# A change to a kernel

A Trainium2 kernel in raw Bass. Each change is traced through the code before it is run; then its result is given, and at the end why.

## The inputs

From the reference program:

~~~python
kernel_name = 'mk_perceiver_d1_seqx_r2_d1a2cd'
~~~

The reference program's inputs, by name, type and shape:

~~~text
x: float32 [8, 128, 512]
ctx_1024: float32 [8, 2048, 512]
L0_xattn_Wq: float32 [512, 512]
L0_xattn_Wk: float32 [512, 512]
L0_xattn_Wv: float32 [512, 512]
L0_xattn_Wo: float32 [512, 512]
L0_attn_key: float32 [1024, 2, 512]
L0_attn_value: float32 [1024, 2, 512]
L0_attn_in_w: float32 [1536, 512]
L0_attn_in_b: float32 [1536]
L0_attn_out_w: float32 [512, 512]
L0_attn_out_b: float32 [512]
L0_ffn_router_w: float32 [8, 512]
L0_ffn_w1: float32 [8, 512, 2048]
L0_ffn_w2: float32 [8, 2048, 512]
~~~

## The kernel

This version passes the check below. Parts that the changes do not touch are left out, as marked.

~~~python
import concourse.bass as bass
from concourse import mybir
from contextlib import ExitStack
from math import sqrt
f32 = mybir.dt.float32
f16 = mybir.dt.float16
i32 = mybir.dt.int32
u32 = mybir.dt.uint32
ALU = mybir.AluOpType
ACT = mybir.ActivationFunctionType
AX = mybir.AxisListType
P = 128
B, T, D = 8, 128, 512
S = 2048
H, HD = 16, 32
EC = D // P
GH = P // HD
G = H // GH
KB = S // 512
KC = S // P
UNITS = 8
# ... lines 22 to 28 left out
def mm_terms(hi_l, lo_l, hi_r, lo_r):
    return ((hi_l, hi_r), (lo_l, hi_r), (hi_l, lo_r))
class Steps:
    def __init__(self, eng, sem, base=0):
        self.eng, self.sem, self.base, self.n = eng, sem, base, 0
# ... lines 34 to 38 left out
def wait_each(eng, *waits):
    for _, value in waits:
        if not isinstance(value, int):
            eng.compute_val(value)
    for sem, value in waits:
        eng.wait_ge(sem, value)
def cross_attention(nc, x, ctxT, wqT, wkT, wvT, woT, wiT, qoT, weights_q, wmax, wscale, x1, ident, ident16, ones, ones16):
    with ExitStack() as c:
        def sb(name, shape, dt):
            return c.enter_context(nc.sbuf_tensor(name, shape, dt))
        def sem(name):
            return c.enter_context(nc.semaphore(name))
        stage = sb("stage", [P, 2, 2, 512], f32)
        ctx_hi = sb("ctx_hi", [P, KB, EC, 512], f16)
        ctx_lo = sb("ctx_lo", [P, KB, EC, 512], f16)
        w_hi = sb("w_hi", [P, 3, EC, D], f16)
        w_lo = sb("w_lo", [P, 3, EC, D], f16)
# ... lines 56 to 94 left out
        stage_in = [sem(f"stage_in{i}") for i in range(2)]
        stage_hi = sem("stage_hi")
        stage_lo = sem("stage_lo")
# ... lines 98 to 103 left out
        xt_split_lo = sem("xt_split_lo")
        q_ready = sem("q_ready")
        q_split_hi = sem("q_split_hi")
        q_split_lo = sem("q_split_lo")
        qs_in = sem("qs_in")
        proj_ready = sem("proj_ready")
        proj_act = sem("proj_act")
        k_low = sem("k_low")
        ks_in = [sem(f"ks_in{i}") for i in range(2)]
        m_ready = sem("m_ready")
        m_read = sem("m_read")
        diag_ready = sem("diag_ready")
        row_ready = sem("row_ready")
        row_set = sem("row_set")
# ... lines 118 to 123 stand in the diff
        ot_ready = sem("ot_ready")
        o_ready = sem("o_ready")
        x1_ready = sem("x1_ready")
        v_step = sem("v_step")
        wq_in = [sem(f"wq_in{i}") for i in range(2)]
        wq_seen = sem("wq_seen")
        wq_step = sem("wq_step")
        wmax_ready, wmax_moved = sem("wmax_ready"), sem("wmax_moved")
        wq_scaled = sem("wq_scaled")
        wq_round, wq_int = sem("wq_round"), sem("wq_int")
        wq_out = [sem(f"wq_out{i}") for i in range(2)]
        ctx_v = ctxT.rearrange("b (c p) s -> b p c s", p=P)
        W_ORDER = (2, 1, 0)
        w_stage = [probs[:, 0:2, :], probs[:, 2:4, :], v_sb[:, 1, 0:8, :]]
        w_stage = [w.rearrange("p a n -> p (a n)").rearrange("p (c d) -> p c d", c=EC) for w in w_stage]
        USES = ([("k", 0, i) for i in range(KB)] + [("v", 1, i) for i in (0, 1, 2)]
                + [("k", 1, i) for i in range(KB)] + [("v", 1, 3)]
                + [("k", 2, i) for i in range(KB)] + [("v", 1, i) for i in (4, 5)]
                + [("k", 3, i) for i in range(KB)] + [("v", 1, i) for i in (6, 7)] + [("v", 0, i) for i in range(8)])
        FILL = {0: [(1, i) for i in (6, 7)], 1: [(1, i) for i in range(8, 12)],
                2: [(1, i) for i in range(12, 16)], 3: [(0, i) for i in range(10, 16)]}
        def weight_piece(n):
            third, e = n // EC, n % EC
            src = wiT[:, 512 * third:512 * third + 512] if third < 3 else qoT
            return src[P * e:P * e + P, :]
        def use_k(b, g, kb):
            return 8 + 32 * b + USES.index(("k", g, kb))
        def use_v(b, half, n):
            at = USES.index(("v", half, n))
# ... lines 153 to 163 stand in the diff
            n = 2 * b + (g - 1) // 2 + 1 if g else 2 * b
            eng.wait_ge(ks_in[(g - 1) % 2], 192 * n)
        with nc.Block() as block:
            @block.sync
            def _(sp):
                def load_w(i):
                    w = (wqT, wkT, wvT)[W_ORDER[i]].rearrange("(c p) d -> p c d", p=P)
                    sp.dma_start(w_stage[i], w).then_inc(w_in[i], 16)
                def load_ctx(b, s):
                    n = 8 * b + s
# ... lines 174 to 180 stand in the diff
                    waits = [(q_split_hi, b + 1), (q_split_lo, b + 1)]
                    if not first_batch(b):
                        waits.append((s_ready, 32 * b))
                    wait_each(sp, *waits)
                    for row, part in ((0, q_hi), (HD, q_hi), (2 * HD, q_lo)):
                        for j in range(GH):
                            sp.dma_start(qs[row:row + HD, j:H:GH, :], part[HD * j:HD * j + HD, :, :]).then_inc(qs_in, 16)
                def stack_k(b, g):
                    waits = [(proj_act, use_k(b, g, KB - 1) + 1), (k_low, 16 * b + 4 * g + KB)]
                    if g >= 2 or not first_batch(b):
                        waits.append((s_ready, 8 * (4 * b + g - 1)))
                    wait_each(sp, *waits)
                    for row, part in ((0, k_hi), (HD, k_lo), (2 * HD, k_hi)):
                        for j in range(GH):
                            sp.dma_start(ks[row:row + HD, g % 2, j, :], part[HD * j:HD * j + HD, :]).then_inc(ks_in[g % 2], 16)
# ... lines 196 to 199 left out
                sp.dma_start(x1[:, :, :], x.rearrange("b p d -> p b d")).then_inc(x_in, 16)
# ... lines 201 to 203 left out
                sp.dma_start(wo[:, :, :], woT.rearrange("(c p) d -> p c d", p=P)).then_inc(wo_in, 16)
# ... lines 205 to 217 left out
                with sp.Fori(1, B - 1) as b:
# ... lines 219 to 221 left out
            def _(gp):
# ... lines 223 to 242 left out
                def body(b, last):
                    for g in range(G):
                        e = 32 * b + UNITS * g
                        if first_batch(b):
# ... lines 247 to 252 left out
                        if first_batch(b):
# ... lines 254 to 257 left out
                        if first_batch(b):
# ... lines 259 to 276 left out
            def _(act):
                def split_w(i):
                    act.wait_ge(w_in[i], 16)
                    act.activation(w_hi[:, W_ORDER[i]], w_stage[i], ACT.Copy, scale=WSCALE).then_inc(w_hi_ready, 1)
                def split_ctx(b, s):
                    act.wait_ge(stage_in[s % 2], 16 * (4 * b + s // 2 + 1))
                    if not first_batch(b):
                        used = use_k(b - 1, 3, s // 2) if s < 6 else use_v(b - 1, 1, 7)
                        act.wait_ge(proj_ready, used + 1)
                    act.activation(ctx_hi[:, s // 2, 2 * (s % 2):2 * (s % 2) + 2, :], stage[:, s % 2], ACT.Copy).then_inc(stage_hi, 1)
                def copy_v(b, half, n):
                    act.wait_ge(proj_ready, use_v(b, half, n) + 1)
                    if not first_batch(b):
                        act.wait_ge(pv_done, 32 * b if half else 32 * b - 16)
                    elif n == 0 and half == 1:
                        act.wait_ge(w_lo_ready, 3)
                    act.activation(v_sb[:, half, 2 * n:2 * n + 2, :],
                                   proj[bank(USES.index(("v", half, n)))][:, :].rearrange("p (c d) -> p c d", c=2),
                                   ACT.Copy, scale=1.0 / WSCALE).then_inc(proj_act, 1)
                def split_k(b, g, kb):
                    act.wait_ge(proj_ready, use_k(b, g, kb) + 1)
                    if kb == 0:
                        wait_k_stacked(act, b, g)
                    act.activation(k_hi[:, 512 * kb:512 * kb + 512], proj[bank(USES.index(("k", g, kb)))][:, :], ACT.Copy,
                                   scale=1.0 / WSCALE).then_inc(proj_act, 1)
# ... lines 302 to 305 left out
                def exp(b, g, u):
                    e = 32 * b + UNITS * g + u
                    act.wait_ge(s_ready, e + 1)
                    if not (first_batch(b) and g == 0 and u < 4):
# ... lines 310 to 319 left out
                def split_q(b):
                    act.wait_ge(q_ready, b + 1)
                    if not first_batch(b):
# ... lines 323 to 326 left out
                split_ctx(0, 0)
                split_ctx(0, 1)
                copy_v(0, 0, 0)
                split_w(1)
                split_ctx(0, 2)
                split_ctx(0, 3)
# ... lines 333 to 336 left out
                split_ctx(0, 4)
                split_ctx(0, 5)
                copy_v(0, 0, 2)
                copy_v(0, 0, 3)
                split_ctx(0, 6)
                split_ctx(0, 7)
# ... lines 343 to 346 left out
                def body(b, last):
                    for kb in range(KB):
                        split_k(b, 0, kb)
                    for n in range(3):
                        copy_v(b, 1, n)
                    for g in range(G):
                        if g < 3:
                            for kb in range(KB):
                                split_k(b, g + 1, kb)
                        elif not last:
                            for n in range(5):
                                if n < 4:
                                    split_ctx(b + 1, 4 + n)
                                copy_v(b + 1, 0, n)
                        if g == 2 and not last:
                            split_ctx(b + 1, 0)
                            split_ctx(b + 1, 1)
                        set_row(b, g)
# ... lines 365 to 380 stand in the diff
                body(B - 1, True)
            @block.vector
            def _(dve):
                steps = Steps(dve, v_step)
                def split_w(i):
# ... lines 386 to 393 stand in the diff
                    dve.wait_ge(proj_act, use_k(b, g, kb) + 1)
                    dve.scalar_tensor_tensor(k_lo[:, 512 * kb:512 * kb + 512], proj[bank(USES.index(("k", g, kb)))][:, :], 1.0 / WSCALE,
                                             k_hi[:, 512 * kb:512 * kb + 512], ALU.mult, ALU.subtract).then_inc(k_low, 1)
                def normalise(b):
                    if not (isinstance(b, int) and b == 0):
                        dve.wait_ge(xt_ready, b)
                    dve.tensor_scalar(xn[:, :], x1[:, bass.ds(b, 1), :].rearrange("p a d -> p (a d)"),
                                      mv[:, bass.ds(b, 1), 0], rs[:, bass.ds(b, 1)],
                                      ALU.subtract, ALU.mult).then_inc(xn_ready, 1)
                def split_xt(b):
                    dve.wait_ge(xt_split_hi, b + 1)
                    dve.tensor_tensor(xt_lo[:, :, :], misc[:, :].rearrange("p (c t) -> p c t", c=EC), xt_hi[:, :, :],
                                      ALU.subtract).then_inc(xt_split_lo, 1)
                def split_q(b):
# ... lines 408 to 410 left out
                def maximum(b, g, u):
                    dve.wait_ge(m_ready, 32 * b + UNITS * g + u + 1)
                    dve.reduce_max(mx[:, u // 2, u % 2:u % 2 + 1], sc[u % 2][:, :], AX.X).then_inc(m_read, 1)
                def maxima_to_diag(b, g, steps):
                    dve.wait_ge(m_read, 32 * b + UNITS * g + UNITS)
# ... lines 416 to 422 left out
                def add_probs(b, g, part):
                    e = 32 * b + UNITS * g
# ... lines 425 to 441 left out
                split_ctx(0, 0)
                split_ctx(0, 1)
                split_w(1)
                split_ctx(0, 2)
                split_ctx(0, 3)
# ... lines 447 to 459 left out
                for s in range(4, 8):
                    split_ctx(0, s)
# ... lines 462 to 468 left out
                def body(b, last):
                    first = first_batch(b)
# ... lines 471 to 479 left out
                    for g in range(G):
                        for u in range(UNITS):
# ... lines 482 to 484 left out
                            if g == 3 and not last and u % 2 == 0:
                                split_ctx(b + 1, 4 + u // 2)
# ... lines 487 to 492 left out
                        if g == 2 and not last:
                            split_ctx(b + 1, 0)
                            split_ctx(b + 1, 1)
                        for part in range(4):
# ... lines 497 to 499 left out
                            if not last:
# ... lines 501 to 504 left out
                                if g == 2 and part >= 2:
                                    split_ctx(b + 1, part)
# ... lines 507 to 520 left out
                weight_steps.did(dve.reduce_max(wscale[:, :], wq_all[:, :, :].rearrange("p q w -> p w q"), AX.X))
                weight_steps.wait()
                weight_steps.did(dve.tensor_scalar(wscale[:, :], wscale[:, :], 1.0 / QMAX, QFLOOR, ALU.mult, ALU.max))
                weight_steps.wait()
                dve.reciprocal(wq_inv[:, :], wscale[:, :]).then_inc(wq_scaled, 1)
                body(B - 1, True)
                finish_group(B - 1, 3, Steps(dve, v_step, LN_STEPS + PER * B - 1))
                add_x(B - 1)
            @block.tensor
            def _(pe):
                pe.wait_ge(rows_set, 1)
                def wait_bank(b, at):
                    pe.wait_ge(proj_act, 8 + 32 * b + at - 1)
                    before = at - 2
                    if before >= 0 or not first_batch(b):
# ... lines 536 to 546 stand in the diff
                            wait_bank(b - 1, at)
# ... lines 548 to 563 stand in the diff
                    at = USES.index(("k", g, kb))
                    if term == 0:
                        wait_bank(b, at)
                    w_part, x_part = mm_terms(w_hi, w_lo, ctx_hi, ctx_lo)[term]
                    for e in range(EC):
                        last = pe.matmul(proj[bank(at)][:, :], w_part[:, 1, e, P * g:P * g + P], x_part[:, kb, e, :],
                                         start=term == 0 and e == 0, stop=term == 2 and e == EC - 1)
                    if term == 2:
                        last.then_inc(proj_ready, 1)
                def scores_for_max(b, g, u):
                    w = 32 * b + UNITS * g + u
                    if u == 0:
                        pe.wait_ge(ks_in[g % 2], 192 * (2 * b + g // 2 + 1))
                    if g == 0 and u == 0:
                        pe.wait_ge(qs_in, 192 * (b + 1))
# ... lines 579 to 588 left out
                def maxima_to_row(b, g, last):
# ... lines 590 to 594 left out
                    elif first_batch(b):
# ... lines 596 to 600 left out
                def scores_transposed(b, g, u):
                    w = 32 * b + UNITS * g + u
                    if u == 0:
                        pe.wait_ge(row_set, 4 * b + g + 1)
                    if u >= 2:
                        pe.wait_ge(e_ready, w - 1)
                    else:
                        pe.wait_ge(m_read, 32 * b + UNITS * g + UNITS - 1 + u)
                    for i in range(2):
                        ck = 2 * u + i
                        for j in range(GH):
                            last = pe.matmul(sc[u % 2][:, 512 * i + P * j:512 * i + P * j + P],
                                             ks[0:QKM, g % 2, j, P * ck:P * ck + P], qs[0:QKM, 4 * g + j, :],
                                             start=True, stop=True)
                    last.then_inc(s_ready, 1)
                def times_v(b, g, u):
                    w = 32 * b + UNITS * g + u
                    pe.wait_ge(e_ready, w + 1)
                    if u == 0:
                        if not (isinstance(b, int) and b == 0 and g == 0):
                            pe.wait_ge(ot_ready, 4 * b + g)
                    if u == 0 and g % 2 == 0:
                        pe.wait_ge(proj_act, use_v(b, g // 2, 7) + 1)
                    for i in range(2):
                        ck = 2 * u + i
                        for j in range(GH):
                            at = (4 * g + j) % 8 * HD
                            last = pe.matmul(po[HD * j:HD * j + HD, 0:T], v_sb[:, g // 2, ck, at:at + HD],
                                             probs[:, u % 4, 512 * i + P * j:512 * i + P * j + P],
                                             start=ck == 0, stop=ck == KC - 1, tile_position=(0, HD * j))
                    last.then_inc(pv_done, 1)
                def denominators(b, g):
                    pe.wait_ge(sum_v, 16 * b + 4 * g + 4)
                    pe.wait_ge(sum_g, 8 * b + 2 * g + 2)
                    parts = [(acc, 512 * i) for acc in (acc_v, acc_g) for i in range(2)]
                    for n, (acc, at) in enumerate(parts):
                        for j in range(GH):
                            last = pe.matmul(po[HD * j:HD * j + HD, T:2 * T], ones[:, 0:HD],
                                             acc[:, at + P * j:at + P * j + P], start=n == 0,
                                             stop=n == len(parts) - 1, tile_position=(0, HD * j))
                    last.then_inc(group_done, 1)
# ... lines 642 to 648 left out
                def project_q(b):
                    pe.wait_ge(xt_split_lo, b + 1)
                    for g in range(G):
                        n_mm = 0
                        for w_part, x_part in mm_terms(w_hi, w_lo, xt_hi, xt_lo):
                            for e in range(EC):
                                last = pe.matmul(misc[:, P * g:P * g + P], w_part[:, 0, e, P * g:P * g + P],
                                                 x_part[:, e, :], start=n_mm == 0, stop=n_mm == 3 * EC - 1)
                                n_mm += 1
# ... lines 658 to 665 left out
                for piece in range(16):
                    project_v(0, 0, piece)
# ... lines 668 to 671 left out
                def body(b, last):
                    first = first_batch(b)
                    for piece in range(12):
                        project_k(b, 0, piece)
                        if piece == 5 and not first:
                            denominators(b - 1, 3)
                    for piece in range(6):
                        project_v(b, 1, piece)
                    if not first:
                        project_out(b - 1)
                    for g in range(G):
                        for u in range(UNITS):
                            scores_for_max(b, g, u)
                            if g < 3:
                                project_k(b, g + 1, u)
                            elif not last:
                                project_v(b + 1, 0, u)
                            if g and u == 3:
                                denominators(b, g - 1)
                        if g < 3:
                            for piece in range(UNITS, 12):
                                project_k(b, g + 1, piece)
                        elif not last:
                            for piece in (8, 9):
                                project_v(b + 1, 0, piece)
                        maxima_to_row(b, g, last)
# ... lines 698 to 705 stand in the diff
                                transpose_xn(b + 1)
                            if g == 2 and u == 5 and not last:
                                project_q(b + 1)
                body(0, False)
                with pe.Fori(1, B - 1) as b:
                    body(b, False)
                body(B - 1, True)
                denominators(B - 1, 3)
                project_out(B - 1)
def rsqrt_from_std(dve, steps, rs, std, var):
    steps.did(dve.reciprocal(rs[:, :], std[:, :]))
    steps.wait()
    steps.did(dve.tensor_tensor(std[:, :], rs[:, :], rs[:, :], ALU.mult))
    steps.wait()
# ... lines 720 to 734 left out
                gp.memset(ident[:, :], 0.0).then_inc(zeroed, 1)
                gp.wait_ge(zeroed, 1)
                gp.affine_select(out=ident[:, :], in_=ident[:, :], compare_op=ALU.not_equal, fill=1.0, base=0,
                                 pattern=[[-1, P]], channel_multiplier=1).then_inc(zeroed, 1)
                gp.wait_ge(zeroed, 2)
                gp.tensor_copy(ident16[:, :], ident[:, :]).then_inc(made, 1)
                gp.wait_ge(made, 3)
E_, F = 8, 2048
TOPK = 2
CAP = int(1.25 * B * T * TOPK / E_) + 1
FQ = F // 512
CT = -(-CAP // P)
NST = 4
ORDER = [("a", 0), ("a", 1), ("b", 0), ("a", 2), ("b", 1), ("a", 3), ("b", 2), ("b", 3)]
# ... lines 749 to 754 stand in the diff
    src = (w1 if kind == "a" else w2)[bass.ds(e, 1), :, :].rearrange("a r n -> (a r) n")
    if kind == "a":
        return src.rearrange("(c p) f -> p c f", p=P)[:, :, 512 * q:512 * q + 512]
    return src[512 * q:512 * q + 512, :].rearrange("(c p) h -> p c h", p=P)
def split_high(act, stage, stage_in, w_hi, stage_hi, e, s):
    act.wait_ge(stage_in[s % NST], 16 * (2 * e + s // NST + 1))
    act.activation(w_hi[:, s], stage[:, s % NST], ACT.Copy, scale=WSCALE).then_inc(stage_hi, 1)
def split_low(dve, stage, w_hi, w_lo, stage_hi, stage_lo, e, s):
    dve.wait_ge(stage_hi, 8 * e + s + 1)
    dve.scalar_tensor_tensor(w_lo[:, s], stage[:, s % NST], WSCALE, w_hi[:, s],
                             ALU.mult, ALU.subtract).then_inc(stage_lo, 1)
def quantised_self_attention(nc, weights_q, wscale, in_b, out_b, w1, w2, stage, stage_in, x1, ident, ident16):
    E3 = 3 * D
    PAIRS = B // 2
    HALF = B // 2
    with ExitStack() as c:
        def sb(name, shape, dt):
            return c.enter_context(nc.sbuf_tensor(name, shape, dt))
        def sem(name):
            return c.enter_context(nc.semaphore(name))
# ... lines 775 to 782 left out
        prod = stage[:, :, :, :].rearrange("p n c f -> p (n c f)").rearrange("p (i k d) -> p i k d", i=2, k=B)
# ... lines 784 to 824 left out
        with nc.Block() as block:
            @block.sync
            def _(sp):
                sp.dma_start(wi_q[:, :, :, :], weights_q[:, 0:3, :, :]).then_inc(wi_in, 16)
                sp.dma_start(bi[:, :], in_b.rearrange("(a d) -> a d", a=1).to_broadcast([P, E3])).then_inc(bias_in, 16)
                sp.dma_start(qo_q[:, :, :], weights_q[:, 3, :, :]).then_inc(wo_in, 16)
                sp.dma_start(bo[:, :], out_b.rearrange("(a d) -> a d", a=1).to_broadcast([P, D])).then_inc(bias_in, 16)
                sp.wait_ge(prod_summed, 2 * B)
                for s in range(NST):
                    sp.dma_start(stage[:, s], quarter(w1, w2, 0, s)).then_inc(stage_in[s], 16)
# ... lines 835 to 869 left out
            def _(act):
# ... lines 871 to 884 left out
                def exp(half):
                    act.wait_ge(diff_ready, half + 1)
                    s_half = scores[:, HALF * half:HALF * half + HALF]
# ... lines 888 to 908 left out
            def _(dve):
# ... lines 910 to 977 left out
                def softmax(half):
                    dve.wait_ge(sum_read, HALF * (half + 1))
                    s_q = scores[:, HALF * half:HALF * half + HALF]
                    s_h = s_q.rearrange("p q k h -> p q h k")
                    r = row[:, HALF * half:HALF * half + HALF, :]
# ... lines 983 to 985 left out
                    dve.wait_ge(exp_ready, half + 1)
# ... lines 987 to 1044 left out
            def _(pe):
# ... lines 1046 to 1061 left out
                for t in range(B):
# ... lines 1063 to 1067 left out
                    for n in range(3):
                        n_mm = 0
                        for x_part in (xt_hi, xt_lo):
                            for e in range(EC):
                                last = pe.matmul(px[t % 2][:, D * n:D * n + D], x_part[:, t % 2, e, :],
                                                 wi_q[:, n, e, :], start=n_mm == 0, stop=n_mm == 2 * EC - 1)
                                n_mm += 1
# ... lines 1075 to 1120 left out
def route(nc, rwT, w1, w2, stage, w_hi, w_lo, stage_in, stage_hi, stage_lo, x1, slot_i, gates, xbuf, ident):
    with ExitStack() as c:
        def sb(name, shape, dt):
            return c.enter_context(nc.sbuf_tensor(name, shape, dt))
        def sem(name):
            return c.enter_context(nc.semaphore(name))
# ... lines 1127 to 1145 left out
        before = sb("before", [P, B, E_], f16)
# ... lines 1147 to 1158 left out
        rw_in, zeroed, filled = sem("rw_in"), sem("zeroed3"), sem("filled")
        made = sem("made3")
        v_step = sem("v_step3")
        var_ready, std_ready = sem("var_ready3"), sem("std_ready3")
        xn_ready, xt_ready, xt_read, logit_ready = (sem(n) for n in ("xn_ready3", "xt_ready3", "xt_read3", "logit_ready"))
        before_ready = sem("before_ready")
        both_ready, rank_ready, gap_ready, exp_ready, send_ready, sent = (
            sem(n) for n in ("both_ready", "rank_ready", "gap_ready", "exp_ready3", "send_ready", "sent"))
        with nc.Block() as block:
            @block.sync
            def _(sp):
                sp.dma_start(rw[:, :, :], rwT.rearrange("(c p) e -> p c e", p=P)).then_inc(rw_in, 16)
                sp.wait_ge(zeroed, 1)
                rows = E_ * CAP
# ... lines 1173 to 1179 stand in the diff
            @block.gpsimd
            def _(gp):
                gp.memset(zeros[:, :], 0.0).then_inc(zeroed, 1)
                gp.memset(ones_sq[:, :], 1.0).then_inc(made, 1)
                gp.iota(expert_i[:, :], [[1, E_]], base=0, channel_multiplier=0).then_inc(made, 1)
                gp.wait_ge(made, 2)
                gp.affine_select(out=upper[:, :], in_=ones_sq[:, :], compare_op=ALU.is_gt, fill=0.0, base=0,
                                 pattern=[[1, P]], channel_multiplier=-1).then_inc(made, 1)
                gp.wait_ge(send_ready, 1)
                gp.wait_ge(filled, 16 * (-(-E_ * CAP // P)))
                for t in range(B):
                    for k in range(TOPK):
                        gp.indirect_dma_start(xbuf, bass.IndirectOffsetOnAxis(ap=send_i[:, k, t:t + 1], axis=0),
                                              xn3[:, t, :], None, bounds_check=E_ * CAP - 1, oob_is_err=False).then_inc(sent, 16)
# ... lines 1194 to 1199 stand in the diff
                    act.wait_ge(xt_ready, t + 1)
# ... lines 1201 to 1208 stand in the diff
                    split_high(act, stage, stage_in, w_hi, stage_hi, 0, s)
            @block.vector
            def _(dve):
                steps = Steps(dve, v_step)
                def do(instruction):
                    steps.did(instruction)
                    steps.wait()
                for t in range(B):
                    steps.did(dve.bn_stats(st[:, t, :], x1[:, t, :]))
                steps.wait()
                for t in range(B):
                    steps.did(dve.bn_aggr(mv[:, t, :], st[:, t, :]))
                steps.wait()
                dve.tensor_scalar(var[:, :], mv[:, :, 1], EPS, None, ALU.add).then_inc(var_ready, 1)
                dve.wait_ge(std_ready, 1)
                rsqrt_from_std(dve, steps, rs, std, var)
                for t in range(B):
                    dve.tensor_scalar(xn3[:, t, :], x1[:, t, :], mv[:, t, 0:1], rs[:, t:t + 1],
# ... lines 1227 to 1232 stand in the diff
                do(dve.tensor_copy(logits[:, :, :], pl[:, :].rearrange("p (t e) -> p t e", t=B)))
                for t in range(B):
                    steps.did(dve.max(top[:, t, :], logits[:, t, :]))
                steps.wait()
                for t in range(B):
                    steps.did(dve.max_index(top_i[:, t, :], top[:, t, :], logits[:, t, :]))
                dve.tensor_tensor(gap[:, :], top[:, :, 1], top[:, :, 0], ALU.subtract).then_inc(gap_ready, 1)
                steps.wait()
                do(dve.tensor_copy(chosen[:, :, :].rearrange("p k t -> p t k"), top_i[:, :, 0:TOPK]))
                for k in range(TOPK):
                    steps.did(dve.tensor_tensor(hot[:, k], chosen[:, k, :].unsqueeze(2).to_broadcast([P, B, E_]),
                                                expert_f[:, :].unsqueeze(1).to_broadcast([P, B, E_]), ALU.is_equal))
                steps.wait()
                dve.tensor_tensor(both[:, :, :], hot[:, 0], hot[:, 1], ALU.add).then_inc(both_ready, 1)
# ... lines 1247 to 1252 left out
                do(dve.tensor_scalar(gates[:, 0, :], e2[:, :], 1.0, None, ALU.add))
                do(dve.reciprocal(gates[:, 0, :], gates[:, 0, :]))
                do(dve.tensor_tensor(gates[:, 1, :], gates[:, 0, :], e2[:, :], ALU.mult))
                dve.wait_ge(rank_ready, 1)
                do(dve.tensor_copy(rank_e[:, :, :], pr[:, :].rearrange("p (t e) -> p t e", t=B)))
                for k in range(TOPK):
                    steps.did(dve.tensor_tensor(masked[:, k], hot[:, k], rank_e[:, :, :], ALU.mult))
                steps.wait()
                do(dve.tensor_reduce(rank[:, :, :], masked[:, :, :, :], AX.X, ALU.add))
                do(dve.tensor_scalar(keep[:, :, :], rank[:, :, :], float(CAP), None, ALU.is_lt))
                do(dve.tensor_scalar(slot[:, :, :], rank[:, :, :], float(CAP - 1), None, ALU.min))
                do(dve.scalar_tensor_tensor(slot[:, :, :], chosen[:, :, :], float(CAP), slot[:, :, :], ALU.mult, ALU.add))
                do(dve.tensor_scalar(send[:, :, :], keep[:, :, :], -DROPPED, DROPPED, ALU.mult, ALU.add))
                do(dve.tensor_tensor(send[:, :, :], send[:, :, :], slot[:, :, :], ALU.add))
# ... lines 1267 to 1273 stand in the diff
                pe.wait_ge(rw_in, 16)
                def transpose_xn(t):
                    pe.wait_ge(xn_ready, t + 1)
                    if t >= 2:
                        pe.wait_ge(xt_read, t - 1)
                    for e in range(EC):
                        last = pe.transpose(pt[t % 2][:, P * e:P * e + P], xn3[:, t, P * e:P * e + P], ident[:, :])
                    last.then_inc(xt_ready, 1)
                transpose_xn(0)
                for t in range(B):
                    if t + 1 < B:
                        transpose_xn(t + 1)
                    pe.wait_ge(xt_read, t + 1)
                    for e in range(EC):
# ... lines 1288 to 1295 left out
def experts(nc, w1, w2, stage, w_hi, w_lo, stage_in, stage_hi, stage_lo, xbuf, obuf, ident):
    with ExitStack() as c:
        def sb(name, shape, dt):
            return c.enter_context(nc.sbuf_tensor(name, shape, dt))
        def sem(name):
            return c.enter_context(nc.semaphore(name))
# ... lines 1302 to 1314 left out
        a_done = sem("a_done")
        h_step, h_ready = sem("h_step"), sem("h_ready")
        b_done = sem("b_done")
        o_ready, o_stored = sem("o_sb_ready"), sem("o_stored")
        def wait_used(eng, e, s):
            kind, q = ORDER[s]
            if kind == "a":
                eng.wait_ge(a_ready, 16 * (e - 1) + 4 * q + 4)
            else:
                eng.wait_ge(b_done, 4 * (e - 1) + q + 1)
        with nc.Block() as block:
            @block.sync
            def _(sp):
                def load(e, s):
                    if not isinstance(e, int):
# ... lines 1330 to 1336 stand in the diff
                        load(e, s)
            @block.gpsimd
            def _(gp):
                def load_x(e):
                    for i in range(CT):
                        row = e * CAP + P * i
                        gp.dma_start(xg[0:ROWS[i], i, :], xbuf[bass.ds(row, ROWS[i]), :]).then_inc(xg_in, 16)
                def store(e):
                    gp.wait_ge(o_ready, CT * e + CT)
                    for i in range(CT):
                        row = e * CAP + P * i
                        gp.dma_start(obuf[bass.ds(row, ROWS[i]), :], o_sb[0:ROWS[i], i, :]).then_inc(o_stored, 16)
                load_x(0)
                def body(e):
                    gp.wait_ge(xt_ready, EC * e + EC)
# ... lines 1352 to 1359 left out
            def _(act):
                def split(e, s):
                    if not (isinstance(e, int) and e == 0):
                        wait_used(act, e, s)
                    split_high(act, stage, stage_in, w_hi, stage_hi, e, s)
# ... lines 1365 to 1376 left out
                for s in range(EARLY, 7):
# ... lines 1378 to 1399 left out
            def _(dve):
                def split(e, s):
                    split_low(dve, stage, w_hi, w_lo, stage_hi, stage_lo, e, s)
# ... lines 1403 to 1423 left out
                for s in range(EARLY, 7):
# ... lines 1425 to 1447 left out
            def _(pe):
                def wait_split(e, s):
                    wait_each(pe, (stage_hi, 8 * e + s + 1), (stage_lo, 8 * e + s + 1))
# ... lines 1451 to 1462 left out
                def hidden(e, q):
# ... lines 1464 to 1467 left out
                    for f in range(4):
# ... lines 1469 to 1471 left out
                        n_mm = 0
                        for w_part, x_part in mm_terms(w_hi, w_lo, xt_hi, xt_lo):
                            for i in range(EC):
                                last = pe.matmul(ph[f % 2][:, 0:CAP], w_part[:, s, i, P * f:P * f + P], x_part[:, i, :],
                                                 start=n_mm == 0, stop=n_mm == 3 * EC - 1)
                                n_mm += 1
                        last.then_inc(a_ready, 1)
                def output(e, q, chunks):
# ... lines 1480 to 1484 left out
                    for f in chunks:
                        pe.wait_ge(h_ready, 16 * e + 4 * q + f + 1)
                        at = 4 * (q % 2) + f
                        for i in range(CT):
                            rows = slice(P * i, P * i + ROWS[i])
                            for n, (h_part, w_part) in enumerate(mm_terms(h_hi, h_lo, w_hi, w_lo)):
                                last = pe.matmul(po[i][0:ROWS[i], :], h_part[:, at, rows], w_part[:, s, f, :],
# ... lines 1492 to 1513 left out
def combine(nc, x1, slot_i, gates, obuf, out):
    with ExitStack() as c:
# ... lines 1516 to 1518 left out
        with nc.Block() as block:
# ... lines 1520 to 1535 left out
            def _(sp):
                for t in range(B):
                    sp.wait_ge(summed, t + 1)
                    sp.dma_start(out[t], x1[:, t, :]).then_inc(stored, 16)
                sp.wait_ge(stored, 16 * B)
def build_block(nc, x, ctxT, wqT, wkT, wvT, woT, wiT, in_b, qoT, out_b, rwT, w1, w2, out):
# ... lines 1542 to 1545 left out
    with ExitStack() as c:
        def sb(name, shape, dt):
            return c.enter_context(nc.sbuf_tensor(name, shape, dt))
# ... lines 1549 to 1558 left out
        stage_in = [c.enter_context(nc.semaphore(f"w_in{i}")) for i in range(NST)]
        stage_hi, stage_lo = (c.enter_context(nc.semaphore(n)) for n in ("w_hi_ready", "w_lo_ready"))
        with nc.sbuf_tensor("stage_w", [P, NST, EC, 512], f32) as stage:
            quantised_self_attention(nc, weights_q, wscale, in_b, out_b, w1, w2, stage, stage_in, x1, ident, ident16)
            with nc.sbuf_tensor("w_hi3", [P, 8, EC, 512], f16) as w_hi, nc.sbuf_tensor("w_lo3", [P, 8, EC, 512], f16) as w_lo:
                split = (stage, w_hi, w_lo, stage_in, stage_hi, stage_lo)
# ... lines 1565 to 1584 left out
~~~

## The check

Each version is built for the chip and then run in the instruction-level simulator with its race detector on. The run must end, and the outputs must be finite and agree with the reference within bounds. A version can fail by a data race, a semaphore race, a deadlock, NaN or inf, wrong values, a read of memory that it has not written, or a refusal by the build. The simulator fills memory that was never written with NaN and refuses most reads of bytes that still belong to an earlier tile.

## Change 1, to the kernel above

~~~diff
--- before.py
+++ after.py
@@ -118,6 +118,7 @@
         s_ready = sem("s_ready")
         e_ready = sem("e_ready")
         pv_done = sem("pv_done")
+        stage_hi_v = sem("stage_hi_v")
         sum_v = sem("sum_v")
         sum_g = sem("sum_g")
         group_done = sem("group_done")
@@ -153,11 +154,22 @@
             return 8 + 32 * b + at if half else 32 * b + at - 24
         def bank(use_in_body):
             return use_in_body % 2
+        DVE_HIGH = (2, 3)
+        def high_parts_done(b, s):
+            if first_batch(b):
+                return stage_hi, s + 1
+            if s in DVE_HIGH:
+                return stage_hi_v, 2 * (b - 1) + DVE_HIGH.index(s) + 1
+            return stage_hi, 8 + 6 * (b - 1) + (s if s > 3 else s + 2) - 1
         def first_batch(b):
             return isinstance(b, int) and b == 0
         def fill_after(g, unit, last):
             pieces = FILL[g] if not (last and g == 3) else []
-            return pieces[0:2] if unit < 0 else pieces[2 + unit:3 + unit]
+            thirds = [(half, piece, term) for half, piece in pieces for term in range(3)]
+            if unit < 0:
+                return thirds[0:3]
+            rest = thirds[3:]
+            return rest[unit * len(rest) // UNITS:(unit + 1) * len(rest) // UNITS] if unit < UNITS else []
         def wait_k_stacked(eng, b, g):
             if isinstance(b, int) and b == 0 and g == 0:
                 return
@@ -174,7 +186,7 @@
                     if not isinstance(b, int):
                         sp.compute_val(b * (D * S) * 4)
                     if not (first_batch(b) and s < 2):
-                        wait_each(sp, (stage_hi, n - 1), (stage_lo, n - 1))
+                        wait_each(sp, (stage_lo, n - 1))
                     src = ctx_v[bass.ds(b, 1), :, 2 * (s % 2):2 * (s % 2) + 2, 512 * (s // 2):512 * (s // 2) + 512]
                     sp.dma_start(stage[:, s % 2], src.rearrange("a p c s -> (a p) c s")).then_inc(stage_in[s % 2], 16)
                 def stack_q(b):
@@ -365,16 +377,14 @@
                         for u in range(-1, UNITS):
                             if u >= 0:
                                 exp(b, g, u)
-                            for half, piece in fill_after(g, u, last):
-                                if piece % 2:
+                            for half, piece, term in fill_after(g, u, last):
+                                if piece % 2 and term == 2:
                                     copy_v(b if half else b + 1, half, piece // 2)
                             if not last:
                                 if g == 2 and u == 3:
                                     split_xt(b + 1)
                                 if g == 2 and u == 6:
                                     split_q(b + 1)
-                                if g == 2 and u in (5, 7):
-                                    split_ctx(b + 1, 2 + (u == 7))
                 body(0, False)
                 with act.Fori(1, B - 1) as b:
                     body(b, False)
@@ -386,8 +396,14 @@
                     dve.wait_ge(w_hi_ready, i + 1)
                     dve.scalar_tensor_tensor(w_lo[:, W_ORDER[i]], w_stage[i], WSCALE, w_hi[:, W_ORDER[i]],
                                              ALU.mult, ALU.subtract).then_inc(w_lo_ready, 1)
+                def ctx_high(b, s):
+                    dve.wait_ge(stage_in[s % 2], 16 * (4 * b + s // 2 + 1))
+                    dve.wait_ge(proj_ready, use_k(b - 1, 3, s // 2) + 1)
+                    dve.tensor_copy(ctx_hi[:, s // 2, 2 * (s % 2):2 * (s % 2) + 2, :], stage[:, s % 2]).then_inc(stage_hi_v, 1)
                 def split_ctx(b, s):
-                    dve.wait_ge(stage_hi, 8 * b + s + 1)
+                    if s in DVE_HIGH and not first_batch(b):
+                        ctx_high(b, s)
+                    dve.wait_ge(*high_parts_done(b, s))
                     at = (slice(None), s // 2, slice(2 * (s % 2), 2 * (s % 2) + 2))
                     dve.tensor_tensor(ctx_lo[at], stage[:, s % 2], ctx_hi[at], ALU.subtract).then_inc(stage_lo, 1)
                 def split_k(b, g, kb):
@@ -536,11 +552,11 @@
                         kind, g, kb = USES[before]
                         if kind == "k":
                             pe.wait_ge(k_low, 16 * b + 4 * g + kb + 1 - (16 if before < 0 else 0))
-                def project_v(b, half, piece):
+                def project_v(b, half, piece, terms=range(3)):
                     n, c = piece // 2, piece % 2
                     at = USES.index(("v", half, n))
                     out = proj[bank(at)][:, 256 * c:256 * c + 256]
-                    if c == 0:
+                    if c == 0 and 0 in terms:
                         if half:
                             wait_bank(b, at)
                         elif not first_batch(b):
@@ -548,16 +564,15 @@
                         elif n >= 2:
                             pe.wait_ge(proj_act, n - 1)
                         if not half and n % 2 == 0:
-                            wait_each(pe, (stage_hi, 8 * b + n + 2), (stage_lo, 8 * b + n + 2))
+                            pe.wait_ge(stage_lo, 8 * b + n + 2)
                     kb, at = piece // 4, P * (piece % 4)
                     wv = slice(256 * half, 256 * half + 256)
-                    n_mm = 0
-                    for x_part, w_part in mm_terms(ctx_hi, ctx_lo, w_hi, w_lo):
+                    for term in terms:
+                        x_part, w_part = mm_terms(ctx_hi, ctx_lo, w_hi, w_lo)[term]
                         for e in range(EC):
                             last = pe.matmul(out, x_part[:, kb, e, at:at + P], w_part[:, 2, e, wv],
-                                             start=n_mm == 0, stop=n_mm == 3 * EC - 1)
-                            n_mm += 1
-                    if c == 1:
+                                             start=term == 0 and e == 0, stop=term == 2 and e == EC - 1)
+                    if c == 1 and 2 in terms:
                         last.then_inc(proj_ready, 1)
                 def project_k(b, g, piece):
                     kb, term = piece // 3, piece % 3
@@ -698,8 +713,8 @@
                         for u in range(-1, UNITS + 1):
                             if 0 <= u < UNITS:
                                 scores_transposed(b, g, u)
-                            for half, piece in fill_after(g, u, last):
-                                project_v(b if half else b + 1, half, piece)
+                            for half, piece, term in fill_after(g, u, last):
+                                project_v(b if half else b + 1, half, piece, (term,))
                             if u > 0:
                                 times_v(b, g, u - 1)
                             if g == 2 and u == 2 and not last:
@@ -749,6 +764,7 @@
 SLOT = {item: s for s, item in enumerate(ORDER)}
 ROWS = [min(P, CAP - P * i) for i in range(CT)]
 EARLY = 4
+LOADED = 2
 DROPPED = 4096.0
 def quarter(w1, w2, e, s):
     kind, q = ORDER[s]
@@ -1173,7 +1189,7 @@
                 for r in range(0, rows, P):
                     n = min(P, rows - r)
                     sp.dma_start(xbuf[r:r + n, :], zeros[0:n, :]).then_inc(filled, 16)
-                for s in range(NST, NST + EARLY):
+                for s in range(NST, NST + LOADED):
                     sp.wait_ge(stage_hi, s - NST + 1)
                     sp.wait_ge(stage_lo, s - NST + 1)
                     sp.dma_start(stage[:, s % NST], quarter(w1, w2, 0, s)).then_inc(stage_in[s % NST], 16)
@@ -1194,6 +1210,8 @@
                 gp.wait_ge(sent, 16 * B * TOPK)
             @block.scalar
             def _(act):
+                for s in range(2):
+                    split_high(act, stage, stage_in, w_hi, stage_hi, 0, s)
                 act.wait_ge(var_ready, 1)
                 act.activation(std[:, :], var[:, :], ACT.Sqrt).then_inc(std_ready, 1)
                 for t in range(B):
@@ -1201,8 +1219,6 @@
                     if t >= 2:
                         act.wait_ge(logit_ready, t - 1)
                     act.activation(xt[:, t % 2], pt[t % 2][:, :].rearrange("p (c t) -> p c t", c=EC), ACT.Copy).then_inc(xt_read, 1)
-                for s in range(2):
-                    split_high(act, stage, stage_in, w_hi, stage_hi, 0, s)
                 act.wait_ge(gap_ready, 1)
                 act.activation(e2[:, :], gap[:, :], ACT.Exp).then_inc(exp_ready, 1)
                 for s in range(2, EARLY):
@@ -1227,6 +1243,8 @@
                                       ALU.subtract, ALU.mult).then_inc(xn_ready, 1)
                 dve.wait_ge(xn_ready, B)
                 do(dve.tensor_tensor(x1[:, :, :], x1[:, :, :], xn3[:, :, :], ALU.add))
+                for s in range(2):
+                    split_low(dve, stage, w_hi, w_lo, stage_hi, stage_lo, 0, s)
                 dve.wait_ge(made, 3)
                 do(dve.tensor_copy(expert_f[:, :], expert_i[:, :]))
                 dve.wait_ge(logit_ready, B)
@@ -1267,7 +1285,7 @@
                 dve.tensor_copy(send_i[:, :, :], send[:, :, :]).then_inc(send_ready, 1)
                 dve.tensor_copy(slot_i[:, :, :], slot[:, :, :])
                 dve.tensor_tensor(gates[:, :, :], gates[:, :, :], keep[:, :, :], ALU.mult)
-                for s in range(EARLY):
+                for s in range(2, EARLY):
                     split_low(dve, stage, w_hi, w_lo, stage_hi, stage_lo, 0, s)
             @block.tensor
             def _(pe):
@@ -1330,7 +1348,7 @@
                         sp.compute_val(e * (D * F) * 4)
                     wait_each(sp, (stage_hi, 8 * e + s - NST + 1), (stage_lo, 8 * e + s - NST + 1))
                     sp.dma_start(stage[:, s % NST], quarter(w1, w2, e, s)).then_inc(stage_in[s % NST], 16)
-                for s in range(NST + EARLY, 8):
+                for s in range(NST + LOADED, 8):
                     load(0, s)
                 with sp.Fori(1, E_) as e:
                     for s in range(8):
~~~

### Trace

1. Hunks in order.
- New semaphore `stage_hi_v`.
- `high_parts_done` and `DVE_HIGH = (2, 3)` are added; `fill_after` now yields (half, piece, term) thirds, spread over units.
- SP `load_ctx` drops its `stage_hi` wait and keeps `stage_lo`.
- ACT `copy_v` fires on the third with `term == 2`; ACT's `split_ctx(b + 1, 2)` and `(…, 3)` are removed.
- DVE gains `ctx_high`, which writes `ctx_hi`; `split_ctx` waits through `high_parts_done`.
- PE `project_v` takes `terms`; its start/stop flags follow term and e; its wait is on `stage_lo` only.
- The PE fill loop calls it with `(term,)`.
- Route and experts: `LOADED = 2` replaces `EARLY` in the SP prefetch, ACT's high splits 0 and 1 move to the front, DVE's low splits 0 and 1 move forward, and the experts' loads start at `NST + LOADED`.

2. `high_parts_done` counts. ACT now increments `stage_hi` 8 times for batch 0, then 6 times per batch in the order s = 0, 1, 4, 5, 6, 7. For b = 1 the formula gives s=0: 8+0+2-1 = 9; s=1: 10; s=4: 8+4-1 = 11; s=7: 14. For b = 2, s=0: 15. These match the increments. `stage_hi_v` for b = 1 gives 1 and 2, for b = 7 it gives 13 and 14. The DVE order is 0, 1 (g == 2), then 2, 3 (`part >= 2`), then 4 to 7 at g == 3, so the counts are monotone.

3. Does the lone `stage_lo` wait in `load_ctx` let a DMA overwrite `stage` under ACT's read? `stage_lo` n-1 comes after the DVE `tensor_tensor` for load n-2, which itself waited for that slot's high part through `dve.wait_ge(*high_parts_done(b, s))`. ACT's read finished before that increment, so the chain orders it. The same chain covers PE's read of `ctx_hi` behind `stage_lo`.

4. Can `ctx_high` overwrite `ctx_hi[:, 1]` while PE reads it? Readers of kb = 1 in batch b-1 are `project_v` pieces 4 to 7 and `project_k(…, kb=1)`. Half 1 pieces 6 and 7 are filled at g=0, and half 0 pieces 4 to 7 precede the batch. `dve.wait_ge(proj_ready, use_k(b - 1, 3, s // 2) + 1)` names `project_k(b-1, 3, 1)`, issued on PE during g=2, after all of them, and matmuls complete in program order. That is ordered. The copy is f32 to f16 within SBUF, and the following wait on `stage_hi_v` covers the read-after-write on DVE.

5. PSUM groups in `project_v`: c=0 and c=1 share one bank in columns 0:256 and 256:512. Thirds run piece by piece, so the c=0 group is complete before c=1's start clears the bank's bits. Work interleaved between thirds goes to `sc`, `po` and `misc`, not the `proj` tensors. The split sums stay correct.

6. Where do the thirds now land? For g=0, pieces 6 and 7 give 6 thirds: three at unit -1, then `rest` of 3. Slices `unit*3//8` place them at units 2, 5 and 7. ACT's `copy_v(b, 1, 3)` moves to u=7. The next consumer of that bank is `project_k(b, 2, 1)` at g=1, with at=13, waiting for use 11; ACT reaches that copy at the end of g=0. No cycle there.

7. For g=1, pieces 8 to 11 give 12 thirds: three at -1, then 9 over 8 units, finishing at unit 7. PE's piece 10 waits through `wait_bank` for the use two earlier, a k use already split. Nothing in g=1 needs v of half 1, because `times_v` reads `v_sb[:, g // 2]` with g // 2 = 0.

8. For g=2, `FILL[2]` is pieces 12 to 15 of half 1. Who needs them, and when? `times_v` has:
`if u == 0 and g % 2 == 0: pe.wait_ge(proj_act, use_v(b, g // 2, 7) + 1)`.
At g=2 that is `use_v(b, 1, 7)`. Position of ("v", 1, 7) in `USES`: 4 + 3 + 4 + 1 + 4 + 2 + 4 = 22 for n=6, so 23 for n=7. The value is 8 + 32b + 23 + 1 = 32b + 32. For b = 0 the threshold is 32.

9. How high is `proj_act` before that copy? The initial part gives 8 (half 0, n = 0 to 7, as the offset 8 in `use_k` states). ACT then increments once per use in order, so uses 0 to 22 give 31. The 32nd increment is `copy_v(0, 1, 7)` itself; each `proj_act` increment seen belongs to one use. Some startup lines are left out, but thresholds such as `8 + 32 * b + at - 1` fix this numbering.

10. Old placement: `pieces[0:2]` at -1, piece 14 at unit 0, piece 15 at unit 1. PE at u=1 ran `scores_transposed(1)`, `project_v` piece 15, then `times_v(b, 2, 0)`. Piece 15 was therefore issued just ahead of the wait.

11. New placement at g=2: `thirds` has 12 entries, and -1 takes piece 12. `rest` has 9 entries: unit 0 takes [0:1] (piece 13 term 0), unit 1 takes [1:2] (piece 13 term 1), unit 2 [2:3], and so on; unit 7 takes [7:9], that is piece 15 terms 1 and 2. The `proj_ready` increment for n=7 requires `c == 1 and 2 in terms`, so it comes only at PE unit 7.

12. PE at g=2, u=1: `scores_transposed(0, 2, 1)`, then piece 13 term 1, then `if u > 0: times_v(b, g, u - 1)` with u-1 = 0, which waits for `proj_act` ≥ 32. Not even piece 13 is complete, so n=6 is not signalled either, and `proj_act` stays at 30.

13. Could ACT get there without PE? `copy_v(0, 1, 7)` starts with `act.wait_ge(proj_ready, use_v(0, 1, 7) + 1)`, and that increment sits later on PE's own queue, behind the blocked wait. ACT does exp(0) and exp(1), then waits in exp(2) for `s_ready`, which also needs PE. PE waits on ACT and ACT on PE. The wait is unconditional in batch 0, with no other branch around it.

14. Does an earlier failure precede it? Batch 0 before g=2 uses the `first_batch` branch of `high_parts_done`, with old counts; at g=2 slices 0 and 1 of batch 1 take its last return, with the counts 9 and 10 of step 2. DVE's `ctx_high` for batch 1 comes at g=2 `part >= 2`, with slices 2 and 3 loaded behind `stage_lo`; step 4 orders it.

15. g=3 spreads 18 thirds of half 0 for the next batch, all emitted by unit 7; no `times_v` of the same batch needs them. Route: ACT's early splits write the `w_hi` and read `stage` slots already loaded behind `prod_summed`. SP loads 4 and 5 need `stage_hi`/`stage_lo` 1 and 2, available from the moved splits; experts' loads then begin at 6 and end at 7, so each slice is loaded once. None of this is reached.

16. Weighing: the `ctx_high` and stage hand-offs hold. The thirds schedule pushes piece 15 from unit 1 to unit 7, while `times_v(b, 2, 0)` at unit 1 still waits for its copy. This blocks on every schedule in the first batch, so the expected failure is a hang with PE waiting for `proj_act` ≥ 32.

Verdict before the run: it deadlocks (chance of passing: 2 in 100).

### Result

The version deadlocked.

~~~text
DeadlockException: Deadlock detected!
simulate(): machine quiescent with 40 timeline(s) still parked — deadlock:
  Core 0: ACT waits for PE, PE waits for ACT.
  The program has branches, so an instruction said to be still to come may never run.
  Core 0: ACT is stuck at I-897 (Even
~~~

## Trying a fix

Steps 12 and 13 found this: the PE in the message is parked in `times_v(0, 2, 0)` at `proj_act` 32, and ACT at I-897, whose text is cut, likely in `exp(0, 2, 2)`. The repair makes each unit wait only for its own slice, keeping the spread thirds.

~~~diff
--- before.py
+++ after.py
@@ -635,6 +635,8 @@
                         if not (isinstance(b, int) and b == 0 and g == 0):
                             pe.wait_ge(ot_ready, 4 * b + g)
-                    if u == 0 and g % 2 == 0:
-                        pe.wait_ge(proj_act, use_v(b, g // 2, 7) + 1)
+                    if u == 0 and g == 0:
+                        pe.wait_ge(proj_act, use_v(b, 0, 7) + 1)
+                    elif g == 2:
+                        pe.wait_ge(proj_act, use_v(b, 1, u) + 1)
                     for i in range(2):
                         ck = 2 * u + i
~~~

`times_v(b, 2, u)` reads chunks 2u and 2u+1, which `copy_v(b, 1, u)` writes. Piece 13 ends at unit 2 and piece 15 at unit 7; their readers run at PE units 7 and 8, so both copies can precede them. Group 3 inherits the waits. The risk is a second fault in code not reached before: the batch 1 hand-offs through `stage_hi_v`, or the route prefetch. Their printed counts agree, which outweighs the left-out lines. Chance of passing: 80 in 100.

The patched version passed the check.

The run confirms that the hang is gone and that no second fault shows in the simulator; the patched version was not run on a chip. The printed part of the message does not name PE's wait; steps 11 to 13 place it from the code, and the patch, which alters only that wait, bears them out. The patch cures the fault, and the thirds keep their spread placement. The waits at units 0 to 5 of g=2 name copies made before group 2's trips, so they hold nothing back. The batch hand-offs and route prefetch passed together and were not tested alone.

## Why change 1 failed

A wait on an in-order queue may ask only for work that neither sits behind it on that queue nor depends on work that does; here ACT's copy depends on piece 15. Before the change, `pieces[2 + unit:3 + unit]` put piece 15 at unit 1, just ahead of the wait for the whole half.

A chip would hang too: the code's queue order makes the wait unsatisfiable, a cause the Trainium skill's "Debugging Trainium Hangs" lists.

The trace in hindsight. The verdict was right. Steps 11 to 13 decided it and hold: the placement of the thirds, the count against the wait, and the cycle through exp(2). Step 9's start value leans on left-out startup lines, though `return 8 + 32 * b + USES.index(("k", g, kb))` fixes it. The hang does not test steps 2 to 5 at later batches, or step 15's route hand-offs; the patched version keeps those lines and supports them in the simulator.

To carry over. When producer work is spread over more trips of a loop, compare the trip that issues its last piece with every wait the same in-order queue makes on a result of that piece, and check that a wait for the whole result does not come first.
